# First version of the group-norm spatial gate with median cut: a raw five-engine kernel with hand-placed semaphores

A Trainium2 kernel in raw Bass, reviewed for correctness before it was run.

## The reference

~~~python
import numpy as np
import jax
import jax.numpy as jnp
def _softmax(x, axis=-1):
    return jax.nn.softmax(x, axis=axis)
def _gelu(x):
    return jax.nn.gelu(x, approximate=True)
def _silu(x):
    return jax.nn.silu(x)
def _sigmoid(x):
    return jax.nn.sigmoid(x)
def _layernorm(x, axis=-1, eps=1e-5):
    m = jnp.mean(x, axis=axis, keepdims=True)
    v = jnp.var(x, axis=axis, keepdims=True)
    return (x - m) / jnp.sqrt(v + eps)
def _scatter_add(tgt, idx, src, axis=0):
    return tgt.at[idx].add(src)
def _segment_sum(src, seg, n):
    return jax.ops.segment_sum(src, seg, n)
kernel_name = 'mk_conv_preact_d1_conv_nchw256_05f956'
def setup_inputs(seed: int = 0):
    np.random.seed(seed)
    _w = jnp.asarray
    def _rec_inputs():
        import jax
        import jax.numpy as jnp
        _gk = jax.random.key(seed)
        x = -8.268e-05 + 0.9999 * jax.random.normal(jax.random.fold_in(_gk, 1), (64, 256, 56, 56), jnp.float32)
        return x
    x = _rec_inputs()
    def _L0_conv_setup():
        import jax, jax.numpy as jnp
        import numpy as np
        SPATIAL = 56
        PLANES = 256
        REDUCTION = 16
        REMOVED_RATIO = 0.5
        SPATIAL_IN = SPATIAL * SPATIAL
        HIDDEN = SPATIAL_IN // REDUCTION
        REMOVED_NUM = int(np.round(SPATIAL_IN * REMOVED_RATIO))
        key = jax.random.key(seed)
        k1, k2, k3 = jax.random.split(key, 3)
        B = 64
        x = jax.random.normal(k1, (B, PLANES, SPATIAL, SPATIAL), dtype=jnp.float32)
        W1 = jax.random.normal(k2, (HIDDEN, SPATIAL_IN), dtype=jnp.float32) / np.sqrt(SPATIAL_IN)
        W2 = jax.random.normal(k3, (SPATIAL_IN, HIDDEN), dtype=jnp.float32) / np.sqrt(HIDDEN)
        return {'x': x, 'W1': W1, 'W2': W2}
    _L0_conv_all = _L0_conv_setup()
    _L0_conv_in = {k: v for k, v in _L0_conv_all.items() if k in ('W1', 'W2', )}
    del _L0_conv_all
    return {
        "x": x,
        "L0_conv_W1": _L0_conv_in["W1"],
        "L0_conv_W2": _L0_conv_in["W2"],
    }
def reference(x, L0_conv_W1, L0_conv_W2):
    import jax
    import jax.numpy as jnp
    def _L0_conv_ref(x, W1, W2):
        import jax, jax.numpy as jnp
        import numpy as np
        SPATIAL = 56
        PLANES = 256
        REDUCTION = 16
        REMOVED_RATIO = 0.5
        SPATIAL_IN = SPATIAL * SPATIAL
        HIDDEN = SPATIAL_IN // REDUCTION
        REMOVED_NUM = int(np.round(SPATIAL_IN * REMOVED_RATIO))
        b, c, h, w = x.shape
        y = jnp.mean(x, axis=1).reshape(b, h * w)
        y = jax.nn.relu(jnp.einsum('bi,oi->bo', y, W1))
        y = jax.nn.sigmoid(jnp.einsum('bh,oh->bo', y, W2))
        idx = jnp.argsort(jnp.abs(y), axis=1)[:, :REMOVED_NUM]
        rows = jnp.arange(b)[:, None]
        y = y.at[rows, idx].set(0.0)
        y = y.reshape(b, 1, SPATIAL, SPATIAL)
        return jnp.broadcast_to(y, (b, PLANES, SPATIAL, SPATIAL))
    def _gn(v, G=32, eps=1e-5):
        B_, C_, H_, W_ = v.shape
        g = v.reshape(B_, G, C_ // G, H_, W_)
        m = jnp.mean(g, axis=(2, 3, 4), keepdims=True)
        s = jnp.var(g, axis=(2, 3, 4), keepdims=True)
        return ((g - m) / jnp.sqrt(s + eps)).reshape(v.shape)
    def _ln_c(v, eps=1e-6):
        m = jnp.mean(v, axis=1, keepdims=True)
        s = jnp.var(v, axis=1, keepdims=True)
        return (v - m) / jnp.sqrt(s + eps)
    def _ln_t(v, eps=1e-5):
        m = jnp.mean(v, axis=-1, keepdims=True)
        s = jnp.var(v, axis=-1, keepdims=True)
        return (v - m) / jnp.sqrt(s + eps)
    def _to_tokens(v):
        B_, C_, H_, W_ = v.shape
        return v.reshape(B_, C_, H_ * W_).transpose(0, 2, 1)
    def _from_tokens(t, like):
        B_, C_, H_, W_ = like.shape
        return t.transpose(0, 2, 1).reshape(B_, C_, H_, W_)
    x = x + _L0_conv_ref(_gn(x), L0_conv_W1, L0_conv_W2)
    return x
_drawn_inputs = setup_inputs
def setup_inputs(seed=0):
    import zlib
    import numpy as np
    out = dict(_drawn_inputs(seed))
    spreads = {}
    factors = {}
    for name, (base, spread) in spreads.items():
        noise = np.random.default_rng([zlib.crc32(name.encode()), seed]).standard_normal(out[name].shape)
        drawn = base * np.exp(spread * noise) if base else spread * noise
        out[name] = jnp.asarray(drawn.astype(out[name].dtype))
    for name, factor in factors.items():
        out[name] = (out[name] * factor).astype(out[name].dtype)
    return out
~~~

## The kernel

A first version; none has passed the check yet.

The kernel adds to every image a sigmoid gate computed from its group-normalised channel mean, with the 1568 smallest gate values of each image set to zero. Images go in pairs through six SBUF slots. PE forms group sums, statistics and both linear layers, while ACT takes squares and the sigmoid. DVE finds the cut value four bits at a time, using sixteen copies of each gate as parallel candidates, and settles ties by position. The gate is then spread over all partitions by matmul and added in place, while PE and ACT already work on the next pair.

~~~python
from contextlib import ExitStack
import numpy as np
import concourse.bass as bass
from concourse import mybir
F32, I32, BF16, I16 = mybir.dt.float32, mybir.dt.int32, mybir.dt.bfloat16, mybir.dt.int16
ALU, ACT, AX = mybir.AluOpType, mybir.ActivationFunctionType, mybir.AxisListType
P = 128
CHANNELS, PIXELS, GROUPS, HIDDEN = 256, 56 * 56, 32, 196
CUT = PIXELS // 2
EPS = 1e-5
PAIR_SLOTS = 3
QUARTERS, COPIES = 4, 16
QUARTER = PIXELS // QUARTERS
BANK = QUARTER // 2
CHUNK = 112
CHUNKS = QUARTER // CHUNK
HALF_HIDDEN = HIDDEN // 2
PER_GROUP = (CHANNELS // GROUPS) * PIXELS
BITS, STEPS = 4, 8
PARTS = 7
ADDS = 2 * QUARTERS
def constants():
    p = np.arange(P)
    quarter, copy, image = p // 32, p % 32 // 2, p % 2
    channel_to_rows = (p[:, None] // 4 == p % 32).astype(np.float32)
    row_to_rows = (p[:, None] % 32 == p % 32).astype(np.float32)
    row_to_channels = (p[:, None] % 32 == p // 4).astype(np.float32)
    own = (image[:, None] == np.arange(32) % 2).astype(np.float32)
    before = ((image[:, None] == image) & (quarter[:, None] < quarter) & (copy[:, None] == 0)).astype(np.float32)
    block = (quarter[:, None] == np.arange(QUARTERS)).astype(np.float32) / CHANNELS
    first = (p[:, None] == 32 * (np.arange(8) // 2) + np.arange(8) % 2).astype(np.float32)
    exponent = np.full((P, 1), -0.5, np.float32)
    zero = np.zeros((P, 1), np.float32)
    number = np.arange(32) // 2
    shifts = [BITS * (STEPS - 1 - k) for k in range(STEPS)]
    top = 4
    weights = np.zeros((P, STEPS, 32), np.float32)
    bits = np.zeros((P, STEPS + 1), np.int32)
    for k, shift in enumerate(shifts):
        valid = (number > 0) & ((number < top) | (k > 0))
        weights[:, k] = own * np.where(valid, (number ^ (number - 1)) << shift, 0)
        bits[:, k] = np.where((copy < top) | (k > 0), copy, 0).astype(np.int64) << shift
    turns = np.concatenate([bits[:, :1], bits[:, :-1] ^ bits[:, 1:]], 1).astype(np.int32)
    parts = [channel_to_rows, row_to_rows, row_to_channels, own, before, block, first, exponent, zero]
    table = np.concatenate([*parts, weights.reshape(P, -1)], 1)
    return np.ascontiguousarray(table), turns
def gate_kernel(nc, x, w1, w2, table, turns, out):
    images = x.shape[0]
    pairs = images // 2
    rounds, rest = divmod(pairs, PAIR_SLOTS)
    x_v = x.rearrange("n (p t) h w -> n p t (h w)", p=P)
    out_v = out.rearrange("n (p t) h w -> n p t (h w)", p=P)
    with ExitStack() as ctx:
        def sb(name, shape, dtype=F32):
            return ctx.enter_context(nc.sbuf_tensor(name, shape, dtype))
        def ps(name, shape):
            return ctx.enter_context(nc.psum_tensor(name, shape, F32))
        def sem(name):
            return ctx.enter_context(nc.semaphore(name))
        xs = sb("xs", [P, 2 * PAIR_SLOTS, 2, PIXELS])
        w1_sb = sb("w1_sb", [CHUNK, CHUNKS * QUARTERS, HIDDEN])
        w2_sb = sb("w2_sb", [HALF_HIDDEN, 2, PIXELS])
        consts = sb("consts", [P, table.shape[1]])
        turn = sb("turn", [P, STEPS + 1], I32)
        group_sums = sb("group_sums", [P, QUARTER])
        small = sb("small", [P, 28])
        row_sums = small[:, 0:2]
        minus_mean = small[:, 2:4]
        variance, inv_std, below = (small[:, c:c + 1] for c in range(4, 7))
        candidate = small[:, 7:8].bitcast(I32)
        squares = small[:, 8:8 + PARTS]
        coef = small[:, 15:15 + QUARTERS]
        rank = small[:, 19:21]
        unread = small[:, 21:21 + PARTS]
        pixels = sb("pixels", [CHUNK, CHUNKS * QUARTERS, 2])
        hidden = sb("hidden", [HALF_HIDDEN, 2, 32])
        gate = sb("gate", [P, QUARTER])
        masked = sb("masked", [P, QUARTER])
        ties = sb("ties", [P, QUARTER], BF16)
        kept = sb("kept", [P, 33], I32)
        own_totals = sb("own_totals", [P, 32])
        at = 0
        def part(n):
            nonlocal at
            at += n
            return consts[:, at - n:at]
        channel_to_rows, row_to_rows, row_to_channels = part(P), part(P), part(P)
        own, before = part(32), part(P)
        block_mask, first_copy, exponent, zero = part(QUARTERS), part(8), part(1), part(1)
        weights = part(STEPS * 32)
        sums_ps = ps("sums_ps", [P, 2, 512])
        net_ps = ps("net_ps", [P, 2, 512])
        stat_ps = ps("stat_ps", [P, 512])
        count_ps = ps("count_ps", [P, 512])
        spread_ps = ps("spread_ps", [P, 2, 512])
        mean_ps, mean8_ps, var_ps = stat_ps[:, 0:1], stat_ps[:, 1:2], stat_ps[:, 2:2 + PARTS]
        pixel_ps = stat_ps[0:CHUNK, 16:16 + CHUNKS * QUARTERS]
        part_size = 2 * PIXELS // PARTS
        unread_squares = sums_ps[:].rearrange("p b n -> p (b n)")[:, 0:part_size]
        parts_ps = net_ps[:, 0, 0:HIDDEN]
        hidden_ps = net_ps[0:HALF_HIDDEN, 1, 0:64]
        totals_ps, before_ps = count_ps[:, 0:32], count_ps[:, 32:33]
        const_in = sem("const_in")
        parts_sb = group_sums[:, 0:HIDDEN]
        w1_in = sem("w1_in")
        w2_in = sem("w2_in")
        loaded = [[sem(f"loaded_{i}_{h}") for h in range(2)] for i in range(2 * PAIR_SLOTS)]
        stored = [sem(f"stored_{i}") for i in range(2 * PAIR_SLOTS)]
        sums_made = sem("sums_made")
        sums_kept = sem("sums_kept")
        means_made = sem("means_made")
        means_kept = sem("means_kept")
        squared = sem("squared")
        var_made = sem("var_made")
        var_kept = sem("var_kept")
        inv_made = sem("inv_made")
        coef_made = sem("coef_made")
        pixels_made = sem("pixels_made")
        pixels_kept = sem("pixels_kept")
        parts_made = sem("parts_made")
        parts_kept = sem("parts_kept")
        hidden_made = sem("hidden_made")
        hidden_kept = sem("hidden_kept")
        logits_made = sem("logits_made")
        gate_made = sem("gate_made")
        counted = sem("counted")
        totalled = sem("totalled")
        dve_step = sem("dve_step")
        masked_made = sem("masked_made")
        spread_made = sem("spread_made")
        added = sem("added")
        block = ctx.enter_context(nc.Block())
        def each_pair(eng, body):
            if rounds:
                with eng.Fori(0, rounds) as r:
                    for s in range(PAIR_SLOTS):
                        body(s, lambda per, add=0, r=r, s=s: r * (PAIR_SLOTS * per) + (s * per + add), r)
            for s in range(rest):
                body(s, lambda per, add=0, s=s: (rounds * PAIR_SLOTS + s) * per + add, rounds)
        @block.sync
        def _(sp):
            sp.dma_start(consts[:], table).then_inc(const_in, 16)
            sp.dma_start(turn[:], turns).then_inc(const_in, 16)
            def load(slot, n):
                for h in range(2):
                    cols = slice(h * CUT, (h + 1) * CUT)
                    sp.dma_start(xs[:, slot, :, cols], x_v[n, :, :, cols]).then_inc(loaded[slot][h], 16)
            for n in range(2 * PAIR_SLOTS):
                load(n, n)
                if n == 1:
                    sp.dma_start(w1_sb[:], w1).then_inc(w1_in, 16)
                    sp.dma_start(w2_sb[:], w2).then_inc(w2_in, 16)
            def image(slot, n, r, reload, r_before):
                for h in range(2):
                    cols = slice(h * CUT, (h + 1) * CUT)
                    sp.wait_ge(added, n * ADDS + (h + 1) * (ADDS // 2))
                    sp.dma_start(out_v[n, :, :, cols], xs[:, slot, :, cols]).then_inc(stored[slot], 16)
                    if h == 0 and reload:
                        last = (slot - 1) % (2 * PAIR_SLOTS)
                        sp.wait_ge(stored[last], (r_before + 1) * 32)
                        load(last, n - 1 + 2 * PAIR_SLOTS)
            slots = 2 * PAIR_SLOTS
            looped = max(0, (images + 1) // slots - 2)
            for n in range(slots):
                image(n, n, 0, n > 0 and n - 1 + slots < images, 0)
            if looped > 0:
                with sp.Fori(1, looped + 1) as r:
                    for slot in range(slots):
                        image(slot, r * slots + slot, r, True, r - (slot == 0))
            for n in range((looped + 1) * slots, images):
                image(n % slots, n, n // slots, n - 1 + slots < images, (n - 1) // slots)
            for slot in range(slots):
                sp.wait_ge(stored[slot], 32 * len(range(slot, images, slots)))
        @block.tensor
        def _(pe):
            t = nc.tensor
            def wide(column, m, k=P):
                return column.to_broadcast([k, m])
            def sums(slot, b, t2, n, r):
                if t2 == 0:
                    pe.wait_ge(loaded[slot][b], (r + 1) * 16)
                    if b == 0:
                        pe.wait_ge(squared, n * PARTS)
                for q in range(QUARTERS):
                    lo = b * CUT + q * BANK
                    last = t.matmul(sums_ps[32 * q:32 * q + 32, b, 0:BANK], channel_to_rows[:, 0:32],
                                    xs[:, slot, t2, lo:lo + BANK], start=t2 == 0, stop=t2 == 1)
                if b == 1 and t2 == 1:
                    last.then_inc(sums_made, 1)
            def means(n):
                pe.wait_ge(sums_kept, n + 1)
                pe.wait_ge(pixels_kept, n)
                for b in range(2):
                    t.matmul(mean_ps, row_to_channels, row_sums[:, b:b + 1], start=b == 0, stop=b == 1)
                for b in range(2):
                    last = t.matmul(mean8_ps, row_to_rows, row_sums[:, b:b + 1], start=b == 0, stop=b == 1)
                last.then_inc(means_made, 1)
            def var(n):
                pe.wait_ge(squared, n * PARTS + PARTS)
                t.matmul(var_ps, channel_to_rows, squares, start=True, stop=True).then_inc(var_made, 1)
            def to_pixels(n):
                pe.wait_ge(coef_made, n + 1)
                t.matmul(pixel_ps, wide(minus_mean[:, 1:2], CHUNK),
                         coef.unsqueeze(1).to_broadcast([P, CHUNKS, QUARTERS]), start=True, stop=False)
                for k in range(CHUNKS):
                    last = t.matmul(pixel_ps[:, k * QUARTERS:(k + 1) * QUARTERS],
                                    group_sums[:, k * CHUNK:(k + 1) * CHUNK], coef,
                                    start=False, stop=k == CHUNKS - 1)
                last.then_inc(pixels_made, 1)
            def layers(i):
                pe.wait_ge(pixels_kept, i(2, 2))
                pe.wait_ge(gate_made, i(1))
                for q in range(QUARTERS):
                    t.matmul(parts_ps[32 * q:32 * q + 32, :], wide(zero[0:CHUNK], 32, CHUNK),
                             w1_sb[:, q, :], start=True, stop=False)
                for k in range(CHUNKS):
                    for q in range(QUARTERS):
                        c = k * QUARTERS + q
                        last = t.matmul(parts_ps[32 * q:32 * q + 2, :], pixels[:, c, :],
                                        w1_sb[:, c, :], start=False, stop=k == CHUNKS - 1)
                last.then_inc(parts_made, 1)
                pe.wait_ge(parts_kept, i(1, 1))
                for u in range(2):
                    last = t.matmul(hidden_ps[:, 32 * u:32 * u + 32],
                                    parts_sb[:, u * HALF_HIDDEN:(u + 1) * HALF_HIDDEN],
                                    row_to_rows[:, 0:2].unsqueeze(1).to_broadcast([P, COPIES, 2]),
                                    start=True, stop=True)
                last.then_inc(hidden_made, 1)
                pe.wait_ge(hidden_kept, i(1, 1))
                for b in range(2):
                    for u in range(2):
                        for q in range(QUARTERS):
                            lo = q * QUARTER + b * BANK
                            last = t.matmul(net_ps[32 * q:32 * q + 32, b, 0:BANK], hidden[:, u, :],
                                            w2_sb[:, u, lo:lo + BANK], start=u == 0, stop=u == 1)
                last.then_inc(logits_made, 1)
            def totals(i, k):
                pe.wait_ge(counted, i(STEPS + 1, k + 1))
                t.matmul(totals_ps, wide(below, P), row_to_rows[:, 0:32], start=True, stop=True).then_inc(totalled, 1)
            def ties_before(i):
                pe.wait_ge(counted, i(STEPS + 1, STEPS + 1))
                t.matmul(before_ps, before, below, start=True, stop=True).then_inc(totalled, 1)
            def spread(i, a, c):
                if a == 0 and c == 0:
                    pe.wait_ge(masked_made, i(1, 1))
                n = a * ADDS + c
                if n >= 2:
                    pe.wait_ge(added, i(2 * ADDS, n - 1))
                q, b = divmod(c, 2)
                t.matmul(spread_ps[:, c % 2, 0:BANK], wide(first_copy[:, 2 * q + a:2 * q + a + 1], P),
                         masked[:, b * BANK:(b + 1) * BANK], start=True, stop=True).then_inc(spread_made, 1)
            def stats(s, a, n, r):
                slot = 2 * s + a
                for b in range(2):
                    for t2 in range(2):
                        sums(slot, b, t2, n, r)
                means(n)
                var(n)
                to_pixels(n)
            def body(s, i, r, following=None):
                if following is None:
                    for k in range(STEPS):
                        totals(i, k)
                    ties_before(i)
                    for a in range(2):
                        for c in range(ADDS):
                            spread(i, a, c)
                    return
                s1, i1, r1 = following
                for k in range(STEPS):
                    totals(i, k)
                    if k < 4:
                        sums(2 * s1, k // 2, k % 2, i1(2), r1)
                    if k == 4:
                        means(i1(2))
                ties_before(i)
                var(i1(2))
                to_pixels(i1(2))
                for b in range(2):
                    for t2 in range(2):
                        sums(2 * s1 + 1, b, t2, i1(2, 1), r1)
                for a in range(2):
                    for c in range(ADDS):
                        spread(i, a, c)
                        if (a, c) == (0, 3):
                            means(i1(2, 1))
                        if (a, c) == (1, 3):
                            var(i1(2, 1))
                        if (a, c) == (1, 5):
                            to_pixels(i1(2, 1))
                layers(i1)
            pe.wait_ge(const_in, 32)
            at0 = lambda per, add=0: add
            stats(0, 0, 0, 0)
            stats(0, 1, 1, 0)
            pe.wait_ge(w1_in, 16)
            pe.wait_ge(w2_in, 16)
            layers(at0)
            def after(s, r):
                carry, s1 = divmod(s + 1, PAIR_SLOTS)
                r1 = r + carry
                return s1, lambda per, add=0: r1 * (PAIR_SLOTS * per) + (s1 * per + add), r1
            full = (pairs - 1) // PAIR_SLOTS
            if full:
                with pe.Fori(0, full) as r:
                    for s in range(PAIR_SLOTS):
                        body(s, lambda per, add=0, s=s: r * (PAIR_SLOTS * per) + (s * per + add), r, after(s, r))
            for pair in range(full * PAIR_SLOTS, pairs):
                s, r = pair % PAIR_SLOTS, pair // PAIR_SLOTS
                i = lambda per, add=0, pair=pair: pair * per + add
                body(s, i, r, after(s, r) if pair + 1 < pairs else None)
        @block.scalar
        def _(act):
            sc = nc.scalar
            act.wait_ge(const_in, 32)
            def body(s, i, r):
                for a in range(2):
                    slot, n = 2 * s + a, i(2, a)
                    act.wait_ge(sums_made, n + 1)
                    if a == 1:
                        act.wait_ge(pixels_made, n)
                    for b in range(2):
                        last = sc.activation(group_sums[:, b * BANK:(b + 1) * BANK], sums_ps[:, b, 0:BANK],
                                             ACT.Copy, accum_out=row_sums[:, b:b + 1])
                    last.then_inc(sums_kept, 1)
                    act.wait_ge(means_made, n + 1)
                    sc.mul(minus_mean[:, 0:1], mean_ps, -1.0 / PER_GROUP)
                    sc.mul(minus_mean[:, 1:2], mean8_ps, -8.0 / PER_GROUP).then_inc(means_kept, 1)
                    act.wait_ge(means_kept, n + 1)
                    flat = xs[:, slot].rearrange("p t n -> p (t n)")
                    for j in range(PARTS):
                        if j:
                            act.wait_ge(squared, n * PARTS + j)
                        sc.activation(unread_squares, flat[:, j * part_size:(j + 1) * part_size], ACT.Square,
                                      bias=minus_mean[:, 0:1], accum_out=squares[:, j:j + 1]).then_inc(squared, 1)
                    act.wait_ge(var_made, n + 1)
                    sc.activation(unread, var_ps, ACT.Copy, bias=EPS / PARTS, scale=1.0 / PER_GROUP,
                                  accum_out=variance).then_inc(var_kept, 1)
                    act.wait_ge(pixels_made, n + 1)
                    sc.copy(pixels[:, :, a], pixel_ps).then_inc(pixels_kept, 1)
                act.wait_ge(parts_made, i(1, 1))
                sc.copy(parts_sb, parts_ps).then_inc(parts_kept, 1)
                act.wait_ge(hidden_made, i(1, 1))
                sc.activation(hidden[:].rearrange("p u m -> p (u m)"), hidden_ps, ACT.Relu).then_inc(hidden_kept, 1)
                act.wait_ge(logits_made, i(1, 1))
                act.wait_ge(masked_made, i(1))
                sc.activation(gate[:].rearrange("p (b n) -> p b n", b=2), net_ps[:, :, 0:BANK],
                              ACT.Sigmoid).then_inc(gate_made, 1)
            each_pair(act, body)
        @block.gpsimd
        def _(pool):
            pool.wait_ge(const_in, 32)
            def body(s, i, r):
                for a in range(2):
                    n = i(2, a)
                    pool.wait_ge(var_kept, n + 1)
                    nc.gpsimd.tensor_tensor(inv_std, variance, exponent, ALU.pow).then_inc(inv_made, 1)
                    pool.wait_ge(inv_made, n + 1)
                    if a == 1:
                        pool.wait_ge(pixels_made, n)
                    nc.gpsimd.tensor_scalar(coef, block_mask, inv_std, None, ALU.mult).then_inc(coef_made, 1)
            each_pair(pool, body)
        @block.vector
        def _(dve):
            v = nc.vector
            dve.wait_ge(const_in, 32)
            CHAIN = 2 * STEPS + 7
            def body(s, i, r):
                done = [0]
                def step(instruction):
                    done[0] += 1
                    instruction.then_inc(dve_step, 1)
                    dve.wait_ge(dve_step, i(CHAIN, done[0]))
                step(v.tensor_copy(candidate, turn[:, 0:1]))
                dve.wait_ge(gate_made, i(1, 1))
                value = small[:, 7:8]
                for k in range(STEPS):
                    v.tensor_scalar(ties[:], gate[:], value, None, ALU.is_lt, ALU.add,
                                    accum_out=below).then_inc(counted, 1)
                    v.tensor_tensor(kept[:, 32:33], candidate, turn[:, k + 1:k + 2] if k + 1 < STEPS else
                                    turn[:, STEPS:STEPS + 1], ALU.bitwise_xor)
                    dve.wait_ge(totalled, i(STEPS + 1, k + 1))
                    if k == STEPS - 1:
                        v.tensor_tensor(own_totals[:], totals_ps, own, ALU.mult)
                    step(v.scalar_tensor_tensor(kept[:, 0:32], totals_ps, CUT - 0.5, weights[:, 32 * k:32 * k + 32],
                                                ALU.is_lt, ALU.mult))
                    step(v.tensor_reduce(candidate, kept[:], AX.X, ALU.bitwise_xor))
                v.tensor_scalar(ties[:], gate[:], value, None, ALU.is_equal, ALU.add,
                                accum_out=below).then_inc(counted, 1)
                step(v.scalar_tensor_tensor(own_totals[:], own_totals[:], CUT - 0.5, own_totals[:],
                                            ALU.is_lt, ALU.mult))
                step(v.tensor_reduce(rank[:, 0:1], own_totals[:], AX.X, ALU.max))
                dve.wait_ge(totalled, i(STEPS + 1, STEPS + 1))
                step(v.tensor_tensor(rank[:, 1:2], rank[:, 0:1], before_ps, ALU.add))
                position = masked[:].bitcast(I16)[:, 0:QUARTER]
                step(v.tensor_tensor_scan(position, ties[:], ties[:], rank[:, 1:2], ALU.add, ALU.max))
                step(v.scalar_tensor_tensor(ties[:], position, CUT + 0.5, ties[:], ALU.is_gt, ALU.mult))
                step(v.scalar_tensor_tensor(ties[:], gate[:], value, ties[:], ALU.is_gt, ALU.max))
                v.tensor_tensor(masked[:], gate[:], ties[:], ALU.mult).then_inc(masked_made, 1)
                assert done[0] == CHAIN, done
                for a in range(2):
                    for c in range(ADDS):
                        dve.wait_ge(spread_made, i(2 * ADDS, a * ADDS + c + 1))
                        piece = xs[:, 2 * s + a, :, c * BANK:(c + 1) * BANK]
                        v.tensor_tensor(piece, piece,
                                        spread_ps[:, c % 2, 0:BANK].unsqueeze(1).to_broadcast([P, 2, BANK]),
                                        ALU.add).then_inc(added, 1)
            each_pair(dve, body)
def kernel(x, L0_conv_W1, L0_conv_W2):
    import concourse.bacc as bacc
    from concourse.bass_utils import run_bass_kernel_spmd
    w1 = np.asarray(L0_conv_W1).reshape(HIDDEN, 2, QUARTERS, BANK).transpose(0, 2, 1, 3)
    w1 = w1.reshape(HIDDEN, QUARTERS, CHUNKS, CHUNK).transpose(3, 2, 1, 0)
    w1 = np.ascontiguousarray(w1.reshape(CHUNK, CHUNKS * QUARTERS, HIDDEN))
    w2 = np.asarray(L0_conv_W2).T.reshape(2, HALF_HIDDEN, PIXELS).transpose(1, 0, 2)
    table, turns = constants()
    arrays = {"x": np.ascontiguousarray(x), "w1": w1, "w2": np.ascontiguousarray(w2), "table": table, "turns": turns}
    nc = bacc.Bacc("TRN2", target_bir_lowering=False, num_devices=1)
    ins = [nc.dram_tensor(k, a.shape, mybir.dt.from_np(a.dtype), kind="ExternalInput").ap() for k, a in arrays.items()]
    out = nc.dram_tensor("out", arrays["x"].shape, F32, kind="ExternalOutput").ap()
    gate_kernel(nc, *ins, out)
    result = run_bass_kernel_spmd(nc, [arrays], core_ids=[0])
    return result.results[0]["out"]
~~~

## The check

The check is the build for the chip, then a run in the instruction-level simulator with its race detector on. The run must end, and the outputs must be finite and agree with the reference within bounds. The ways it can end:

A. it passes
B. a data race: two accesses to the same memory (SBUF, PSUM or DRAM) that nothing orders, a PSUM bank conflict among them
C. a semaphore race: a wait that different increments can meet, or an increment or clear that is not ordered with a wait and can change what the wait sees
D. deadlock or hang: instructions wait on each other for ever, whether the build finds the cycle, the simulator stops, or the run times out
E. NaN or inf turns up in an output or on the way
F. wrong values: finite, but they differ from the reference by more than the check allows
G. a read of memory that was never written or still holds another tile's data, or an access out of bounds
H. the build refuses the kernel: no space, an operand or instruction that the hardware rules do not allow, or a check of the builder such as low-precision accumulation
I. the chip stops the program with an error

## The review, before the run

**Space.** The SBUF tensors add up to 212,688 bytes per partition: `xs` 150,528, `w2_sb` 25,088, `w1_sb` 21,952, the rest 15,120. The Trainium skill's SBUF page leaves 224 − 16, about 208 KiB. Padding each tensor to 32 bytes adds about 80 bytes, so it fits narrowly. PSUM takes exactly 8 banks (2+2+1+1+2).

**`xs` slots.** SP loads images 0–5, then images n = 1..58 each reload n+5, so all 64 are loaded. A reload waits `stored[last] >= (r_before+1)*32`, and both half stores are needed to reach that value. PE waits `loaded[slot][b] >= (r+1)*16`. During pair i PE needs images up to 2i+3. The stores of image 2i−1 have already triggered loads up to 2i+4, so there is no cycle. A half store waits `n*ADDS+4` or `+8`, and adds c=0..3 cover exactly pixels 0..1567.

**Trip counts.** ACT, Pool and DVE run 10×3+2 pairs. PE runs `full`=10 rounds plus pairs 30 and 31. SP runs 6+48+10 images. Per pair there are 9 `counted`, 9 `totalled`, 16 `spread_made` and 16 `added`. DVE makes 1+16+6 = 23 steps, which equals `CHAIN`.

**PSUM.**
- `sums_ps`: PE waits `squared >= n*PARTS` before reuse. ACT's squares overwrite it only after `means_made`, which follows `sums_kept`.
- `stat_ps`: `means` waits `pixels_kept`, `var` waits all seven squares, and `to_pixels` waits `coef_made`. No other start falls inside the `pixel_ps` group.
- `net_ps`: parts, hidden and logits alternate through `parts_kept`, `hidden_kept` and `gate_made`. The zero matmul writes all 32 rows of each quadrant, so the two-row accumulations have set bits and ACT's full read finds no unwritten rows. Each start clears only its own quadrant, as the skill's PSUM page describes.
- `count_ps`: DVE finishes its read before the next `counted`.
- `spread_ps`: bank n%2 waits for add n−2. The first two spreads of a pair are covered by `masked_made`, which follows the earlier adds on DVE.

**Same-engine hazards.** ACT waits on itself for `minus_mean` and for the repeated `unread_squares` writes. Pool waits `inv_made`. Each DVE dependence has a later `step` between writer and reader. The `kept[:, 32:33]` and first `own_totals` writes have no increment, but in-order completion of the following stepped operation covers them. `position` aliases `masked` only after all spreads of the previous pair, and it is consumed before `masked` is written.

**Search.** XOR of n^(n−1) over n=1..d gives d. The first step is limited to digits 0–3, so the largest weight is 3<<28, exact in fp32 and inside int32, and no candidate is NaN. `turn` removes the old copy digit and adds the next; the last column clears it. The largest value with fewer than 1568 elements below it is the 1568th smallest. `rank` plus earlier quarters plus the scan gives a 1-based position, and `> CUT + 0.5` matches a stable argsort. Positions stay at or below 3136, inside int16.

**Layouts.** Channel 2p+t belongs to group p//4. W1 is permuted to the half/quarter order of `sums_ps`. W2 and the spread use natural order, with c*392 = q*784+b*392.

**Least trust.** Numerics at the cut come first. Gates sit near 0.5 with spread about 0.011, so neighbouring values at the median differ by about 9e-6. Rounding is below 1e-7, which gives roughly a 1% chance per image that one pair of pixels swaps. A strict elementwise check could see that, while a norm would not. Next come builder rules: Pool `pow` on two tensors, the XOR `tensor_reduce`, the int16 scan output, and the 3-D moving operand against a 2-D output.

Chances: A 63%, B 6%, C 2%, D 3%, E 1%, F 12%, G 2%, H 10%, I 1%.

Forecast: A.

## The result

The version passed the check.

## Why

The pass is the only result shown. No earlier try and no run with a part left out is shown, so every "slip" below is reasoning and not run.

**`sums_ps` serves two engines.** PE forms group sums there and ACT later dumps its squares there. PE's reuse waits `pe.wait_ge(squared, n * PARTS)`, which is all seven squares of every earlier image. ACT reaches its squares only after `act.wait_ge(means_made, n + 1)`, which follows its own copy out. PE has already waited for the same count in `var` of the image before, so this wait repeats an order that PE already has.

**`stat_ps` holds four groups in one bank.** The long accumulation into `pixel_ps` begins with one start, and PE issues no other start in that bank before it ends. `means` waits `pixels_kept, n`, so the next image's starts come after ACT has read the old pixels. Starts of `means` placed between the chunk matmuls would, on the chip, have cleared written-bits and lost partial sums.

**Two-row accumulation in `net_ps`.** The matmul `wide(zero[0:CHUNK], 32, CHUNK)` first writes all 32 rows of each quadrant, and the two-row matmuls then add to it. ACT's `sc.copy(parts_sb, parts_ps)` reads all 128 rows, and the next matmul contracts over all of them. Without the zero matmul, 30 rows of each quadrant would hold unwritten or old data.

**Spread banks.** Spread n of a pair waits `added, i(2 * ADDS, n - 1)`, so add n−2 has left that bank. Spreads 0 and 1 have no such wait. They rest on `masked_made`, which DVE raises after the previous pair's adds.

**Slots.** Image n = 2i+a ends at `added` = 16i+8a+8. The store waits of +4 and +8 match, because 4×392 = 1568 = `CUT`. Pair i needs images up to 2i+3 on PE. From pair 2 on, SP issues that load after the first half of image 2i−2, which belongs to pair i−1, so no cycle forms; images 0–5 are loaded at the start.

**DVE chain.** The pair makes 1+16+6 = 23 steps, equal to `CHAIN`, and the code asserts it. The write of `kept[:, 32:33]` has no increment, but a stepped operation stands between it and the `tensor_reduce` that reads it.

**Search.** Weights n^(n−1) over true candidates 1..d XOR to d. The first digit is held below 4, so the largest weight is 3<<28, exact in fp32 and inside int32. Allowing a first digit of 15 would have put 15<<28 outside int32, and candidates starting with F could be negative or NaN as floats.

**Ties.** `rank` is the count below the cut. Ties in earlier quarters and the scan turn it into a 1-based position, and `CUT + 0.5` keeps positions from 1569 on, the order of a stable argsort. `CUT - 0.5` there would have kept the 1568th element too.

**Layouts.** `sums_ps` splits each half into quarters, and the host permutes W1 to the same order. W2 and the spread use plain quarter order, c·392 = q·784+b·392.

**Space.** The tensors sum to 212,688 bytes against about 212,800. One more [P, 784] fp32 tensor would not have fitted.

**Not settled.** The bounds and the actual error are not shown. It is therefore unknown whether any pixel swapped at the cut, or by how much the check was met. Builder acceptance of Pool `pow`, the XOR `tensor_reduce` and the int16 scan output is shown only by the pass itself.

## On a chip

The cut depends on the order of gate values about 9e-6 apart, and the Trainium skill (ScalarE: Activation LUTs) gives sigmoid a budget of 40 ULP, roughly 2.4e-6 just above 0.5, so a chip run could zero a different pixel near the median. Nothing shown tells how closely the simulator's sigmoid, Pool `pow` and fp32 matmul agree with the chip.

## The review in hindsight

The review called the pass, at 63%. The deciding step was to set every count against its wait with real numbers: 9 `counted`, 9 `totalled`, 16 `spread_made`, 16 `added` and 23 steps a pair, then the slot argument, "so there is no cycle", built on loads up to 2i+4 against a need of 2i+3. Finding what covers the first two spreads, which carry no wait on `added`, closed the least visible PSUM hazard.

One sentence is too broad. For `net_ps` it says "Each start clears only its own quadrant". That holds for the 32-row parts and logits matmuls. The hidden matmuls write 98 partitions, so each start reaches all four quadrants of bank 1, and the start for u=1 clears the bits of u=0. It does no harm, since neither is added to afterwards, but that is the reason to give.

The 10% on builder rules and 12% on values were fair doubts: the code alone does not settle operand rules for Pool `pow` or the XOR reduce, nor the tightness of the bounds.

## What to carry to other kernels

In a hand-synchronised kernel, write down for each buffer its last reader and the wait that the next writer makes, and work the count out for the first, a middle and the last trip. Where a write has no increment of its own, find the later increment, on an instruction of the same compute engine, that covers it, and the wait on that increment before the read. When several accumulation groups share a PSUM bank, list every start by bank and quadrant, and check that none falls inside another group that still adds. When a result hangs on the order of close values, compare the gap between neighbours with the rounding of each step before them.
